# Shorter normalisation lead, moved loop bounds and fewer buffer-reuse waits in a software-pipelined GNN/GRU kernel

A Trainium2 kernel in raw Bass, reviewed for correctness before it was run.

## The reference

~~~python
import numpy as np
import jax
import jax.numpy as jnp
def _softmax(x, axis=-1):
    return jax.nn.softmax(x, axis=axis)
def _gelu(x):
    return jax.nn.gelu(x, approximate=True)
def _silu(x):
    return jax.nn.silu(x)
def _sigmoid(x):
    return jax.nn.sigmoid(x)
def _layernorm(x, axis=-1, eps=1e-05):
    m = jnp.mean(x, axis=axis, keepdims=True)
    v = jnp.var(x, axis=axis, keepdims=True)
    return (x - m) / jnp.sqrt(v + eps)
def _scatter_add(tgt, idx, src, axis=0):
    return tgt.at[idx].add(src)
def _segment_sum(src, seg, n):
    return jax.ops.segment_sum(src, seg, n)
kernel_name = 'mk_adj_preln_d1_adj_r2_cc79fe'
def setup_inputs(seed: int=0):
    np.random.seed(seed)
    _w = jnp.asarray
    def _rec_inputs():
        import jax
        import jax.numpy as jnp
        _gk = jax.random.key(seed)
        x = -0.0002928 + 1 * jax.random.normal(jax.random.fold_in(_gk, 1), (64, 128, 128), jnp.float32)
        _a = jax.random.bernoulli(jax.random.fold_in(_gk, 2), 0.0625, (64, 128, 128))
        adj = _a.astype(jnp.int32)
        return (x, adj)
    x, adj = _rec_inputs()
    def _L0_gnn_setup():
        import jax, jax.numpy as jnp
        import numpy as np
        OUT = 128
        NUM_LAYERS = 3
        def _gru_cell(inp, h, w_ih, w_hh, b_ih, b_hh):
            gi = inp @ w_ih.T + b_ih
            gh = h @ w_hh.T + b_hh
            i_r, i_z, i_n = jnp.split(gi, 3, axis=-1)
            h_r, h_z, h_n = jnp.split(gh, 3, axis=-1)
            r = jax.nn.sigmoid(i_r + h_r)
            z = jax.nn.sigmoid(i_z + h_z)
            n = jnp.tanh(i_n + r * h_n)
            return (1.0 - z) * n + z * h
        key = jax.random.key(seed)
        ks = jax.random.split(key, 8)
        B, N, D = (32, 256, 128)
        x = jax.random.normal(ks[0], (B, N, D), dtype=jnp.float32)
        adj = jax.random.randint(ks[1], (B, N, N), 0, 2, dtype=jnp.int32)
        s = 1.0 / np.sqrt(OUT)
        weight = jax.random.uniform(ks[2], (NUM_LAYERS, OUT, OUT), jnp.float32, -s, s)
        w_ih = jax.random.uniform(ks[3], (3 * OUT, OUT), jnp.float32, -s, s)
        w_hh = jax.random.uniform(ks[4], (3 * OUT, OUT), jnp.float32, -s, s)
        b_ih = jax.random.uniform(ks[5], (3 * OUT,), jnp.float32, -s, s)
        b_hh = jax.random.uniform(ks[6], (3 * OUT,), jnp.float32, -s, s)
        return {'x': x, 'adj': adj, 'weight': weight, 'w_ih': w_ih, 'w_hh': w_hh, 'b_ih': b_ih, 'b_hh': b_hh}
    _L0_gnn_all = _L0_gnn_setup()
    _L0_gnn_in = {k: v for k, v in _L0_gnn_all.items() if k in ('weight', 'w_ih', 'w_hh', 'b_ih', 'b_hh')}
    del _L0_gnn_all
    return {'x': x, 'adj': adj, 'L0_gnn_weight': _L0_gnn_in['weight'], 'L0_gnn_w_ih': _L0_gnn_in['w_ih'], 'L0_gnn_w_hh': _L0_gnn_in['w_hh'], 'L0_gnn_b_ih': _L0_gnn_in['b_ih'], 'L0_gnn_b_hh': _L0_gnn_in['b_hh']}
def reference(x, adj, L0_gnn_weight, L0_gnn_w_ih, L0_gnn_w_hh, L0_gnn_b_ih, L0_gnn_b_hh):
    import jax
    import jax.numpy as jnp
    def _L0_gnn_ref(x, adj, weight, w_ih, w_hh, b_ih, b_hh):
        import jax, jax.numpy as jnp
        import numpy as np
        OUT = 128
        NUM_LAYERS = 3
        def _gru_cell(inp, h, w_ih, w_hh, b_ih, b_hh):
            gi = inp @ w_ih.T + b_ih
            gh = h @ w_hh.T + b_hh
            i_r, i_z, i_n = jnp.split(gi, 3, axis=-1)
            h_r, h_z, h_n = jnp.split(gh, 3, axis=-1)
            r = jax.nn.sigmoid(i_r + h_r)
            z = jax.nn.sigmoid(i_z + h_z)
            n = jnp.tanh(i_n + r * h_n)
            return (1.0 - z) * n + z * h
        A = (adj != 0).astype(x.dtype)
        h = x
        L = weight.shape[0]
        for i in range(L):
            m = jnp.einsum('bnd,de->bne', h, weight[i])
            aggr = jnp.einsum('bst,bsd->btd', A, m)
            h = _gru_cell(aggr, h, w_ih, w_hh, b_ih, b_hh)
        return h
    h = jnp.maximum(_layernorm(x, axis=-1), 0.0)
    x = x + _L0_gnn_ref(h, adj, L0_gnn_weight, L0_gnn_w_ih, L0_gnn_w_hh, L0_gnn_b_ih, L0_gnn_b_hh)
    return x
_drawn_inputs = setup_inputs
def setup_inputs(seed=0):
    import zlib
    import numpy as np
    out = dict(_drawn_inputs(seed))
    spreads = {}
    factors = {}
    for name, (base, spread) in spreads.items():
        noise = np.random.default_rng([zlib.crc32(name.encode()), seed]).standard_normal(out[name].shape)
        drawn = base * np.exp(spread * noise) if base else spread * noise
        out[name] = jnp.asarray(drawn.astype(out[name].dtype))
    for name, factor in factors.items():
        out[name] = (out[name] * factor).astype(out[name].dtype)
    return out
~~~

## The kernel before

This version passed the check below.

~~~python
from contextlib import ExitStack
import concourse.bass as bass
from concourse import mybir
def gnn_residual_kernel(nc, x, adj, weight, w_ih, w_hh, b_ih, b_hh, out):
    f32, f32r, i32 = mybir.dt.float32, mybir.dt.float32r, mybir.dt.int32
    ALU = mybir.AluOpType
    ACT = mybir.ActivationFunctionType
    B, N, D = x.shape
    L = weight.shape[0]
    P = 128
    assert N == P and D == P and L == 3
    PER = 4
    COLS = PER * N
    GROUPS = B // PER
    EPS = 1e-5
    order = []
    for i in range(GROUPS + L - 1):
        order += [(l, i - l) for l in range(L) if 0 <= i - l < GROUPS]
    STEPS = len(order)
    at = {s: n for n, s in enumerate(order)}
    def transpose_slot(n):
        l, g = order[n]
        return max(n - 2, 0) if l == 0 else at[(l - 1, g)] + 2
    def aggregate_slot(n):
        return max(transpose_slot(n), n - 1)
    FIRST = 3 * L
    PERIOD = 2 * L
    ROUNDS = (STEPS - 8 - FIRST) // PERIOD
    AFTER = FIRST + ROUNDS * PERIOD
    LAST = STEPS + 2
    x_v = x.rearrange("b n d -> n b d")
    adj_v = adj.rearrange("b s t -> s b t")
    out_v = out.rearrange("b n d -> n b d")
    ctx = ExitStack()
    with ctx:
        def sb(name, shape, dt=f32):
            return ctx.enter_context(nc.sbuf_tensor(name, shape, dt))
        def sem(name):
            return ctx.enter_context(nc.semaphore(name))
        def layer_sems(name):
            return [sem(f"{name}_{l}") for l in range(L)]
        x_all = sb("x_all", [P, B * D])
        mask_all = sb("mask_all", [P, B * N], f32r)
        adj_raw = [sb(f"adj_raw{p}", [P, PER, N], i32) for p in range(2)]
        out_rows = [sb(f"out_rows{p}", [P, PER, D]) for p in range(2)]
        ident = sb("ident", [P, P])
        w_nat = sb("w_nat", [P, L, P])
        wih_nat = sb("wih_nat", [P, 3, P])
        whh_nat = sb("whh_nat", [P, 3, P])
        wT = sb("wT", [P, L, P])
        wihT = sb("wihT", [P, 3 * P])
        v_hi = [sb(f"v_hi{l}", [P, 3 * P], f32r) for l in range(L)]
        v_lo = [sb(f"v_lo{l}", [P, 3 * P], f32r) for l in range(L)]
        whh_hi = sb("whh_hi", [P, 3 * P], f32r)
        whh_lo = sb("whh_lo", [P, 3 * P], f32r)
        bi = sb("bi", [P, 3])
        bh = sb("bh", [P, 3])
        b_rz = sb("b_rz", [P, 2])
        half_power = sb("half_power", [P, PER])
        stats = [sb(f"stats{p}", [P, PER, 6]) for p in range(2)]
        mean_var = [sb(f"mean_var{p}", [P, PER, 2]) for p in range(2)]
        var_eps = [sb(f"var_eps{p}", [P, PER]) for p in range(2)]
        rstd = [sb(f"rstd{p}", [P, PER]) for p in range(2)]
        normed = sb("normed", [P, COLS])
        relu_nat = [sb(f"relu_nat{p}", [P, COLS]) for p in range(2)]
        nat_hi = [sb(f"nat_hi{l}", [P, COLS], f32r) for l in range(L)]
        nat_lo = [sb(f"nat_lo{l}", [P, COLS], f32r) for l in range(L)]
        g_hi = [sb(f"g_hi{l}", [P, COLS], f32r) for l in range(L)]
        g_lo = [sb(f"g_lo{l}", [P, COLS], f32r) for l in range(L)]
        h = [[sb(f"h{l}_{p}", [P, COLS]) for p in range(2)] for l in range(L + 1)]
        h_hi = [[sb(f"h_hi{l}_{p}", [P, COLS], f32r) for p in range(2)] for l in range(L)]
        h_lo = [[sb(f"h_lo{l}_{p}", [P, COLS], f32r) for p in range(2)] for l in range(L)]
        r_sb = [sb(f"r{l}", [P, COLS]) for l in range(L)]
        z_sb = [sb(f"z{l}", [P, COLS]) for l in range(L)]
        rh = [sb(f"rh{l}", [P, COLS]) for l in range(L)]
        n_sb = [sb(f"n{l}", [P, COLS]) for l in range(L)]
        zd = [sb(f"zd{l}", [P, COLS]) for l in range(L)]
        def bank(name):
            return ctx.enter_context(nc.psum_tensor(name, [P, COLS], f32))
        ps_t, ps_out, ps_g, ps_hn = bank("ps_t"), bank("ps_out"), bank("ps_g"), bank("ps_hn")
        ps_r, ps_in, ps_z, ps_w = bank("ps_r"), bank("ps_in"), bank("ps_z"), bank("ps_w")
        ps_whhT, ps_wihT, ps_wT, ps_v = ps_hn, ps_r, ps_in, [ps_z, ps_w, ps_out]
        x_loaded = [sem(f"x_loaded{p}") for p in range(2)]
        adj_loaded = [sem(f"adj_loaded{p}") for p in range(2)]
        stored = [sem(f"stored{p}") for p in range(2)]
        w_loaded, wih_loaded, whh_loaded, b_loaded = sem("w_loaded"), sem("wih_loaded"), sem("whh_loaded"), sem("b_loaded")
        ident_zero, ident_ready, power_ready = sem("ident_zero"), sem("ident_ready"), sem("power_ready")
        wT_made, wihT_made, whhT_made, v_made = sem("wT_made"), sem("wihT_made"), sem("whhT_made"), sem("v_made")
        wT_ready, wihT_ready, bias_ready = sem("wT_ready"), sem("wihT_ready"), sem("bias_ready")
        weights_hi, weights_lo = sem("weights_hi"), sem("weights_lo")
        bn_done, stats_done, var_done, rstd_done = sem("bn_done"), sem("stats_done"), sem("var_done"), sem("rstd_done")
        normed_done, relu_done, mask_done, h0_done = sem("normed_done"), sem("relu_done"), sem("mask_done"), sem("h0_done")
        transposed = layer_sems("transposed")
        nat_hi_done, nat_lo_done = layer_sems("nat_hi_done"), layer_sems("nat_lo_done")
        h_hi_done, h_lo_done = layer_sems("h_hi_done"), layer_sems("h_lo_done")
        aggregated = layer_sems("aggregated")
        g_hi_done, g_lo_done = layer_sems("g_hi_done"), layer_sems("g_lo_done")
        hn_made, r_made, in_made, z_made = (layer_sems(s) for s in ("hn_made", "r_made", "in_made", "z_made"))
        r_done, z_done, rh_done, pre_done = (layer_sems(s) for s in ("r_done", "z_done", "rh_done", "pre_done"))
        n_done, diff_done, zd_done, h_done = (layer_sems(s) for s in ("n_done", "diff_done", "zd_done", "h_done"))
        out_transposed, out_ready = sem("out_transposed"), sem("out_ready")
        class Step:
            def __init__(self, n, it):
                self.n, self.l, self.g0 = n, *order[n]
                self.it = it
                self.g = self.g0 + 2 * it
                self.parity = self.g0 % 2
                self.pair = self.g0 // 2 + it
                self.in_loop = not isinstance(it, int)
            def before(self):
                return Step(self.n - 1, self.it) if self.n else None
        def steps_in(slot_of, s, it):
            return [Step(n, it) for n in range(max(s - 3, 0), min(s + 6, STEPS)) if slot_of(n) == s]
        transpose_order = sorted(range(STEPS), key=lambda n: (transpose_slot(n), n))
        def transposed_before(st):
            i = transpose_order.index(st.n)
            return Step(transpose_order[i - 1], st.it) if i else None
        def norm_steps(s, it, lead):
            n = s + lead
            return [Step(n, it)] if (5 if lead > 3 else 2) < n < STEPS and order[n][0] == 0 else []
        def run_slots(eng, slot):
            for s in range(FIRST):
                slot(s, 0)
            with eng.Fori(0, ROUNDS) as it:
                for s in range(FIRST, FIRST + PERIOD):
                    slot(s, it)
            for s in range(AFTER, LAST):
                slot(s, 0)
        def gates(s, it):
            return [Step(s, it)] if 0 <= s < STEPS else []
        EARLY = [Step(at[(0, g)], 0) for g in range(3)]
        block = ctx.enter_context(nc.Block())
        @block.sync
        def _(sp):
            def load(g, p):
                sp.dma_start(x_all[:, bass.ts(g, COLS)].rearrange("n (b d) -> n b d", d=D),
                             x_v[:, bass.ts(g, PER), :]).then_inc(x_loaded[p], 16)
                sp.dma_start(adj_raw[p][:, :, :], adj_v[:, bass.ts(g, PER), :]).then_inc(adj_loaded[p], 16)
            def load_after(g, p):
                sp.wait_ge(stats_done, g + 1)
                sp.wait_ge(mask_done, g + 1)
                load(g + 2, p)
            def store(g, p):
                sp.wait_ge(out_ready, g + 1)
                sp.dma_start(out_v[:, bass.ts(g, PER), :], out_rows[p][:, :, :]).then_inc(stored[p], 16)
            STORES_BEHIND = 4
            for p in range(2):
                load(p, p)
            for g in range(STORES_BEHIND):
                load_after(g, g % 2)
            with sp.Fori(0, (GROUPS - 2 - STORES_BEHIND) // 2) as it:
                for p in range(2):
                    load_after(2 * it + (STORES_BEHIND + p), p)
                    store(2 * it + p, p)
            for g in range(GROUPS - 2 - STORES_BEHIND, GROUPS):
                store(g, g % 2)
            for p in range(2):
                sp.wait_ge(stored[p], 16 * (GROUPS // 2))
        @block.gpsimd
        def _(pool):
            pool.memset(ident[:, :], 0.0).then_inc(ident_zero, 1)
            pool.memset(half_power[:, :], -0.5).then_inc(power_ready, 1)
            pool.wait_ge(ident_zero, 1)
            pool.affine_select(out=ident[:, :], in_=ident[:, :], compare_op=ALU.not_equal, fill=1.0, base=0,
                               pattern=[[-1, P]], channel_multiplier=1).then_inc(ident_ready, 1)
            pool.wait_ge(power_ready, 1)
            def inverse_deviation(st):
                pool.wait_ge(var_done, st.g + 1)
                pool.tensor_tensor(rstd[st.parity][:, :], var_eps[st.parity][:, :], half_power[:, :], ALU.pow) \
                    .then_inc(rstd_done, 1)
            def first_nat_lo(st):
                pool.wait_ge(nat_hi_done[0], st.g + 1)
                if st.g0 or st.in_loop:
                    pool.wait_ge(aggregated[0], st.g)
                pool.tensor_tensor(nat_lo[0][:, :], relu_nat[st.parity][:, :], nat_hi[0][:, :].bitcast(f32),
                                   ALU.subtract).then_inc(nat_lo_done[0], 1)
            def difference(st):
                pool.wait_ge(n_done[st.l], st.g + 1)
                if st.l == 0:
                    pool.wait_ge(h0_done, st.g + 1)
                if st.g0 or st.in_loop:
                    pool.wait_ge(h_done[st.l], st.g)
                pool.tensor_tensor(zd[st.l][:, :], h[st.l][st.parity][:, :], n_sb[st.l][:, :], ALU.subtract) \
                    .then_inc(diff_done[st.l], 1)
            def update(st):
                pool.wait_ge(z_done[st.l], st.g + 1)
                pool.wait_ge(diff_done[st.l], st.g + 1)
                pool.tensor_tensor(zd[st.l][:, :], z_sb[st.l][:, :], zd[st.l][:, :], ALU.mult) \
                    .then_inc(zd_done[st.l], 1)
            def state_lo(st):
                pool.wait_ge(h_hi_done[st.l + 1], st.g + 1)
                if st.g0 >= 2 or st.in_loop:
                    pool.wait_ge(z_made[st.l + 1], st.g - 1)
                pool.tensor_tensor(h_lo[st.l + 1][st.parity][:, :], h[st.l + 1][st.parity][:, :],
                                   h_hi[st.l + 1][st.parity][:, :].bitcast(f32), ALU.subtract) \
                    .then_inc(h_lo_done[st.l + 1], 1)
            def slot(s, it):
                if s == 0:
                    for st in EARLY[:2]:
                        inverse_deviation(st)
                        first_nat_lo(st)
                    inverse_deviation(EARLY[2])
                for st in gates(s - 1, it):
                    difference(st)
                    update(st)
                for st in gates(s - 2, it):
                    if st.l < L - 1:
                        state_lo(st)
                for st in norm_steps(s, it, 5):
                    inverse_deviation(st)
                for st in norm_steps(s, it, 3):
                    first_nat_lo(st)
            run_slots(pool, slot)
        @block.scalar
        def _(act):
            act.dma_start(w_nat[:, :, :], weight.rearrange("l d e -> d l e")).then_inc(w_loaded, 16)
            act.dma_start(wih_nat[:, :, :], w_ih.rearrange("(c p) e -> p c e", p=P)).then_inc(wih_loaded, 16)
            act.dma_start(whh_nat[:, :, :], w_hh.rearrange("(c p) e -> p c e", p=P)).then_inc(whh_loaded, 16)
            with nc.allow_non_contiguous_dma(reason="two columns of biases"):
                act.dma_start(bi[:, :], b_ih.rearrange("(c p) -> p c", p=P)).then_inc(b_loaded, 16)
                act.dma_start(bh[:, :], b_hh.rearrange("(c p) -> p c", p=P)).then_inc(b_loaded, 16)
            act.wait_ge(wT_made, 1)
            act.copy(wT[:, :, :].rearrange("p l d -> p (l d)"), ps_wT[:, 0:L * P]).then_inc(wT_ready, 1)
            act.wait_ge(whhT_made, 1)
            act.copy(whh_hi[:, :], ps_whhT[:, 0:3 * P]).then_inc(weights_hi, 1)
            for l in range(L):
                act.wait_ge(v_made, l + 1)
                act.copy(v_hi[l][:, :], ps_v[l][:, 0:3 * P]).then_inc(weights_hi, 1)
            def first_nat_hi(st):
                act.wait_ge(relu_done, st.g + 1)
                if st.g0 or st.in_loop:
                    act.wait_ge(aggregated[0], st.g)
                act.copy(nat_hi[0][:, :], relu_nat[st.parity][:, :]).then_inc(nat_hi_done[0], 1)
            def transposed_hi(st):
                act.wait_ge(transposed[st.l], st.g + 1)
                if st.l == 0:
                    if st.g0 >= 2 or st.in_loop:
                        act.wait_ge(z_made[0], st.g - 1)
                        act.wait_ge(diff_done[0], st.g - 1)
                    act.copy(h_hi[0][st.parity][:, :], ps_t[:, :]).then_inc(h_hi_done[0], 1)
                    act.copy(h[0][st.parity][:, :], ps_t[:, :]).then_inc(h0_done, 1)
                else:
                    if st.g0 or st.in_loop:
                        act.wait_ge(aggregated[st.l], st.g)
                    act.copy(nat_hi[st.l][:, :], ps_t[:, :]).then_inc(nat_hi_done[st.l], 1)
            def aggregate_hi(st):
                act.wait_ge(aggregated[st.l], st.g + 1)
                if st.g0 or st.in_loop:
                    act.wait_ge(z_made[st.l], st.g)
                act.copy(g_hi[st.l][:, :], ps_g[:, :]).then_inc(g_hi_done[st.l], 1)
            def reset_gate(st):
                act.wait_ge(r_made[st.l], st.g + 1)
                if st.g0 or st.in_loop:
                    act.wait_ge(rh_done[st.l], st.g)
                act.activation(r_sb[st.l][:, :], ps_r[:, :], ACT.Sigmoid, bias=b_rz[:, 0:1]).then_inc(r_done[st.l], 1)
            def update_gate(st):
                act.wait_ge(z_made[st.l], st.g + 1)
                if st.g0 or st.in_loop:
                    act.wait_ge(zd_done[st.l], st.g)
                act.activation(z_sb[st.l][:, :], ps_z[:, :], ACT.Sigmoid, bias=b_rz[:, 1:2]).then_inc(z_done[st.l], 1)
            def candidate(st):
                act.wait_ge(pre_done[st.l], st.g + 1)
                if st.g0 or st.in_loop:
                    act.wait_ge(h_done[st.l], st.g)
                act.activation(n_sb[st.l][:, :], rh[st.l][:, :], ACT.Tanh, bias=bi[:, 2:3]).then_inc(n_done[st.l], 1)
            def state_hi(st):
                act.wait_ge(h_done[st.l], st.g + 1)
                if st.g0 >= 2 or st.in_loop:
                    act.wait_ge(z_made[st.l + 1], st.g - 1)
                act.copy(h_hi[st.l + 1][st.parity][:, :], h[st.l + 1][st.parity][:, :]).then_inc(h_hi_done[st.l + 1], 1)
            def slot(s, it):
                if s == 0:
                    for st in EARLY[:2]:
                        first_nat_hi(st)
                    act.wait_ge(bias_ready, 1)
                for st in gates(s - 1, it):
                    update_gate(st)
                for st in steps_in(transpose_slot, s, it):
                    transposed_hi(st)
                own = [st for st in steps_in(aggregate_slot, s, it) if st.n == s]
                for st in own:
                    aggregate_hi(st)
                for st in gates(s, it):
                    reset_gate(st)
                for st in gates(s - 1, it):
                    if st.l < L - 1:
                        state_hi(st)
                for st in steps_in(aggregate_slot, s, it):
                    if st.n > s:
                        aggregate_hi(st)
                for st in gates(s, it):
                    candidate(st)
                for st in norm_steps(s, it, 3):
                    first_nat_hi(st)
            run_slots(act, slot)
        @block.vector
        def _(dve):
            def mask_and_statistics(st):
                dve.wait_ge(x_loaded[st.parity], 16 * (st.pair + 1))
                for b in range(PER):
                    ins = dve.bn_stats(stats[st.parity][:, b, :], x_all[:, bass.ds(st.g * COLS + b * D, D)])
                ins.then_inc(bn_done, 1)
                dve.wait_ge(adj_loaded[st.parity], 16 * (st.pair + 1))
                dve.wait_ge(bn_done, st.g + 1)
                dve.tensor_scalar(mask_all[:, bass.ts(st.g, COLS)],
                                  adj_raw[st.parity][:, :, :].rearrange("s b t -> s (b t)"),
                                  0, None, ALU.not_equal).then_inc(mask_done, 1)
                for b in range(PER):
                    ins = dve.bn_aggr(mean_var[st.parity][:, b, :], stats[st.parity][:, b, :])
                ins.then_inc(stats_done, 1)
                dve.wait_ge(stats_done, st.g + 1)
                dve.tensor_scalar(var_eps[st.parity][:, :], mean_var[st.parity][:, :, 1], EPS, None, ALU.add) \
                    .then_inc(var_done, 1)
            def normalise(st):
                dve.wait_ge(rstd_done, st.g + 1)
                for b in range(PER):
                    ins = dve.tensor_scalar(normed[:, b * D:(b + 1) * D], x_all[:, bass.ds(st.g * COLS + b * D, D)],
                                            mean_var[st.parity][:, b, 0:1], rstd[st.parity][:, b:b + 1],
                                            ALU.subtract, ALU.mult)
                ins.then_inc(normed_done, 1)
                dve.wait_ge(normed_done, st.g + 1)
                if st.g0 >= 2 or st.in_loop:
                    dve.wait_ge(nat_lo_done[0], st.g - 1)
                    dve.wait_ge(transposed[0], st.g - 1)
                dve.tensor_scalar(relu_nat[st.parity][:, :], normed[:, :], 0.0, None, ALU.max).then_inc(relu_done, 1)
            def transposed_lo(st):
                if st.l == 0:
                    dve.wait_ge(h0_done, st.g + 1)
                    dve.tensor_tensor(h_lo[0][st.parity][:, :], ps_t[:, :], h_hi[0][st.parity][:, :].bitcast(f32),
                                      ALU.subtract).then_inc(h_lo_done[0], 1)
                else:
                    dve.wait_ge(nat_hi_done[st.l], st.g + 1)
                    dve.tensor_tensor(nat_lo[st.l][:, :], ps_t[:, :], nat_hi[st.l][:, :].bitcast(f32),
                                      ALU.subtract).then_inc(nat_lo_done[st.l], 1)
            def aggregate_lo(st):
                dve.wait_ge(g_hi_done[st.l], st.g + 1)
                dve.tensor_tensor(g_lo[st.l][:, :], ps_g[:, :], g_hi[st.l][:, :].bitcast(f32), ALU.subtract) \
                    .then_inc(g_lo_done[st.l], 1)
            def reset_product(st):
                dve.wait_ge(hn_made[st.l], st.g + 1)
                dve.wait_ge(r_done[st.l], st.g + 1)
                if st.g0 or st.in_loop:
                    dve.wait_ge(n_done[st.l], st.g)
                dve.scalar_tensor_tensor(out=rh[st.l][:, :], in0=ps_hn[:, :], scalar=bh[:, 2:3], in1=r_sb[st.l][:, :],
                                         op0=ALU.add, op1=ALU.mult).then_inc(rh_done[st.l], 1)
            def candidate_input(st):
                dve.wait_ge(in_made[st.l], st.g + 1)
                dve.wait_ge(rh_done[st.l], st.g + 1)
                dve.tensor_tensor(rh[st.l][:, :], ps_in[:, :], rh[st.l][:, :], ALU.add).then_inc(pre_done[st.l], 1)
            def new_state(st):
                dve.wait_ge(zd_done[st.l], st.g + 1)
                if st.g0 >= 2 or st.in_loop:
                    if st.l < L - 1:
                        dve.wait_ge(diff_done[st.l + 1], st.g - 1)
                        dve.wait_ge(h_lo_done[st.l + 1], st.g - 1)
                        dve.wait_ge(transposed[st.l + 1], st.g - 1)
                    else:
                        dve.wait_ge(out_transposed, st.g - 1)
                dve.tensor_tensor(h[st.l + 1][st.parity][:, :], n_sb[st.l][:, :], zd[st.l][:, :], ALU.add) \
                    .then_inc(h_done[st.l], 1)
            def residual(st):
                dve.wait_ge(out_transposed, st.g + 1)
                if st.g0 >= 2 or st.in_loop:
                    dve.wait_ge(stored[st.parity], 16 * st.pair)
                dve.tensor_tensor(out_rows[st.parity][:, :, :].rearrange("n b d -> n (b d)"), ps_out[:, :],
                                  x_all[:, bass.ts(st.g, COLS)], ALU.add).then_inc(out_ready, 1)
            mask_and_statistics(EARLY[0])
            normalise(EARLY[0])
            dve.wait_ge(wihT_made, 1)
            dve.tensor_copy(wihT[:, :], ps_wihT[:, 0:3 * P]).then_inc(wihT_ready, 1)
            dve.wait_ge(weights_hi, 1)
            dve.tensor_tensor(whh_lo[:, :], ps_whhT[:, 0:3 * P], whh_hi[:, :].bitcast(f32), ALU.subtract) \
                .then_inc(weights_lo, 1)
            dve.wait_ge(b_loaded, 32)
            dve.tensor_tensor(b_rz[:, :], bi[:, 0:2], bh[:, 0:2], ALU.add).then_inc(bias_ready, 1)
            for l in range(L):
                dve.wait_ge(weights_hi, l + 2)
                dve.tensor_tensor(v_lo[l][:, :], ps_v[l][:, 0:3 * P], v_hi[l][:, :].bitcast(f32), ALU.subtract) \
                    .then_inc(weights_lo, 1)
            def slot(s, it):
                if s == 0:
                    for st in EARLY[1:]:
                        mask_and_statistics(st)
                        normalise(st)
                for st in steps_in(transpose_slot, s, it):
                    transposed_lo(st)
                for st in steps_in(aggregate_slot, s, it):
                    if st.n == s:
                        aggregate_lo(st)
                for st in norm_steps(s, it, 5):
                    mask_and_statistics(st)
                for st in norm_steps(s, it, 4):
                    normalise(st)
                for st in gates(s - 1, it):
                    new_state(st)
                for st in gates(s, it):
                    reset_product(st)
                    candidate_input(st)
                for st in steps_in(aggregate_slot, s, it):
                    if st.n > s:
                        aggregate_lo(st)
                for st in gates(s - 2, it):
                    if st.l == L - 1:
                        residual(st)
            run_slots(dve, slot)
        @block.tensor
        def _(pe):
            def transpose4(dst, src):
                for b in range(PER):
                    ins = pe.transpose(dst[:, b * P:(b + 1) * P], src[:, b * P:(b + 1) * P], ident[:, :])
                return ins
            def transpose_state(st):
                if st.l == 0:
                    src = relu_nat[st.parity]
                    pe.wait_ge(relu_done, st.g + 1)
                else:
                    src = h[st.l][st.parity]
                    pe.wait_ge(h_done[st.l - 1], st.g + 1)
                last = transposed_before(st)
                if last and last.l == 0:
                    pe.wait_ge(h_lo_done[0], last.g + 1)
                elif last:
                    pe.wait_ge(nat_lo_done[last.l], last.g + 1)
                transpose4(ps_t, src).then_inc(transposed[st.l], 1)
            def transpose_out(st):
                pe.wait_ge(h_done[L - 1], st.g + 1)
                if st.g0 or st.in_loop:
                    pe.wait_ge(out_ready, st.g)
                transpose4(ps_out, h[L][st.parity]).then_inc(out_transposed, 1)
            def aggregate(st):
                pe.wait_ge(nat_hi_done[st.l], st.g + 1)
                pe.wait_ge(nat_lo_done[st.l], st.g + 1)
                if st.l == 0:
                    pe.wait_ge(mask_done, st.g + 1)
                last = st.before()
                if last:
                    pe.wait_ge(g_lo_done[last.l], last.g + 1)
                for b in range(PER):
                    cols = slice(b * P, (b + 1) * P)
                    mask = mask_all[:, bass.ds(st.g * COLS + b * N, N)]
                    pe.matmul(ps_g[:, cols], nat_hi[st.l][:, cols], mask, start=True, stop=False)
                    ins = pe.matmul(ps_g[:, cols], nat_lo[st.l][:, cols], mask, start=False, stop=True)
                ins.then_inc(aggregated[st.l], 1)
            def product(ps, w_hi, w_lo, gate, a_hi, a_lo, start, stop):
                cols = slice(gate * P, (gate + 1) * P)
                pe.matmul(ps[:, :], w_hi[:, cols], a_hi[:, :], start=start, stop=False)
                pe.matmul(ps[:, :], w_hi[:, cols], a_lo[:, :], start=False, stop=False)
                return pe.matmul(ps[:, :], w_lo[:, cols], a_hi[:, :], start=False, stop=stop)
            def state_part(st, ps, gate, stop):
                return product(ps, whh_hi, whh_lo, gate, h_hi[st.l][st.parity], h_lo[st.l][st.parity], True, stop)
            def aggregate_part(st, ps, gate, start):
                return product(ps, v_hi[st.l], v_lo[st.l], gate, g_hi[st.l], g_lo[st.l], start, True)
            def hidden_candidate(st):
                pe.wait_ge(h_hi_done[st.l], st.g + 1)
                pe.wait_ge(h_lo_done[st.l], st.g + 1)
                last = st.before()
                if last:
                    pe.wait_ge(rh_done[last.l], last.g + 1)
                state_part(st, ps_hn, 2, True).then_inc(hn_made[st.l], 1)
            def reset(st):
                last = st.before()
                if last:
                    pe.wait_ge(r_done[last.l], last.g + 1)
                state_part(st, ps_r, 0, False)
                pe.wait_ge(g_hi_done[st.l], st.g + 1)
                pe.wait_ge(g_lo_done[st.l], st.g + 1)
                aggregate_part(st, ps_r, 0, False).then_inc(r_made[st.l], 1)
            def input_candidate(st):
                last = st.before()
                if last:
                    pe.wait_ge(pre_done[last.l], last.g + 1)
                aggregate_part(st, ps_in, 2, True).then_inc(in_made[st.l], 1)
            def update(st):
                last = st.before()
                if last:
                    pe.wait_ge(z_done[last.l], last.g + 1)
                state_part(st, ps_z, 1, False)
                aggregate_part(st, ps_z, 1, False).then_inc(z_made[st.l], 1)
            pe.wait_ge(ident_ready, 1)
            pe.wait_ge(w_loaded, 16)
            for l in range(L):
                ins = pe.transpose(ps_wT[:, l * P:(l + 1) * P], w_nat[:, l, :], ident[:, :])
            ins.then_inc(wT_made, 1)
            pe.wait_ge(wih_loaded, 16)
            for c in range(3):
                ins = pe.transpose(ps_wihT[:, c * P:(c + 1) * P], wih_nat[:, c, :], ident[:, :])
            ins.then_inc(wihT_made, 1)
            pe.wait_ge(whh_loaded, 16)
            for c in range(3):
                ins = pe.transpose(ps_whhT[:, c * P:(c + 1) * P], whh_nat[:, c, :], ident[:, :])
            ins.then_inc(whhT_made, 1)
            pe.wait_ge(wT_ready, 1)
            pe.wait_ge(wihT_ready, 1)
            for l in range(L):
                pe.matmul(ps_v[l][:, 0:3 * P], wT[:, l, :], wihT[:, :], start=True, stop=True).then_inc(v_made, 1)
            def slot(s, it):
                if s == 0:
                    transpose_state(EARLY[0])
                    aggregate(EARLY[0])
                    pe.wait_ge(weights_lo, L + 1)
                for st in steps_in(transpose_slot, s, it):
                    if st.n:
                        transpose_state(st)
                for st in gates(s - 2, it):
                    if st.l == L - 1:
                        transpose_out(st)
                for st in steps_in(aggregate_slot, s, it):
                    if st.n == s and st.n:
                        aggregate(st)
                for st in gates(s, it):
                    hidden_candidate(st)
                    reset(st)
                for st in steps_in(aggregate_slot, s, it):
                    if st.n > s:
                        aggregate(st)
                for st in gates(s, it):
                    input_candidate(st)
                    update(st)
            run_slots(pe, slot)
_INS = ["x", "adj", "L0_gnn_weight", "L0_gnn_w_ih", "L0_gnn_w_hh", "L0_gnn_b_ih", "L0_gnn_b_hh"]
_OUTS = [((64, 128, 128), "float32")]
def kernel(**inputs):
    import numpy as _np
    import concourse.bacc as _bacc
    from concourse import mybir as _mybir
    from concourse.bass_utils import run_bass_kernel_spmd as _run
    nc = _bacc.Bacc("TRN2", target_bir_lowering=False, num_devices=1)
    arrays, args = {}, []
    for name in _INS:
        a = _np.ascontiguousarray(inputs[name])
        arrays[f"in_{name}_dram"] = a
        args.append(nc.dram_tensor(f"in_{name}_dram", a.shape, _mybir.dt.from_np(a.dtype), kind="ExternalInput").ap())
    for i, (shape, dtype) in enumerate(_OUTS):
        dt = _mybir.dt.from_np(_np.dtype(dtype))
        args.append(nc.dram_tensor(f"out_{i}_dram", shape, dt, kind="ExternalOutput").ap())
    gnn_residual_kernel(nc, *args)
    r = _run(nc, [arrays], core_ids=[0])
    return r.results[0]["out_0_dram"]
~~~

## The change

The schedule brings the layer-norm work for a group closer to its use: statistics and inverse deviation move from five steps ahead to four, and normalisation from four to three. The steady-state loop now starts at slot 11 and still runs five rounds, so the peeled prologue and epilogue cover the irregular steps. Waits in `state_lo` and `new_state` that other waits already imply are dropped, which leaves fewer semaphore operations on Pool and DVE.

~~~diff
--- before.py
+++ after.py
@@ -22,11 +22,11 @@
         l, g = order[n]
         return max(n - 2, 0) if l == 0 else at[(l - 1, g)] + 2
     def aggregate_slot(n):
         return max(transpose_slot(n), n - 1)
-    FIRST = 3 * L
+    FIRST = 3 * L + 2
     PERIOD = 2 * L
-    ROUNDS = (STEPS - 8 - FIRST) // PERIOD
+    ROUNDS = (STEPS - 7 - FIRST) // PERIOD
     AFTER = FIRST + ROUNDS * PERIOD
     LAST = STEPS + 2
     x_v = x.rearrange("b n d -> n b d")
     adj_v = adj.rearrange("b s t -> s b t")
@@ -188,10 +188,8 @@
                 pool.tensor_tensor(zd[st.l][:, :], z_sb[st.l][:, :], zd[st.l][:, :], ALU.mult) \
                     .then_inc(zd_done[st.l], 1)
             def state_lo(st):
                 pool.wait_ge(h_hi_done[st.l + 1], st.g + 1)
-                if st.g0 >= 2 or st.in_loop:
-                    pool.wait_ge(z_made[st.l + 1], st.g - 1)
                 pool.tensor_tensor(h_lo[st.l + 1][st.parity][:, :], h[st.l + 1][st.parity][:, :],
                                    h_hi[st.l + 1][st.parity][:, :].bitcast(f32), ALU.subtract) \
                     .then_inc(h_lo_done[st.l + 1], 1)
             def slot(s, it):
@@ -205,9 +203,9 @@
                     update(st)
                 for st in gates(s - 2, it):
                     if st.l < L - 1:
                         state_lo(st)
-                for st in norm_steps(s, it, 5):
+                for st in norm_steps(s, it, 4):
                     inverse_deviation(st)
                 for st in norm_steps(s, it, 3):
                     first_nat_lo(st)
             run_slots(pool, slot)
@@ -348,15 +346,8 @@
                 dve.wait_ge(rh_done[st.l], st.g + 1)
                 dve.tensor_tensor(rh[st.l][:, :], ps_in[:, :], rh[st.l][:, :], ALU.add).then_inc(pre_done[st.l], 1)
             def new_state(st):
                 dve.wait_ge(zd_done[st.l], st.g + 1)
-                if st.g0 >= 2 or st.in_loop:
-                    if st.l < L - 1:
-                        dve.wait_ge(diff_done[st.l + 1], st.g - 1)
-                        dve.wait_ge(h_lo_done[st.l + 1], st.g - 1)
-                        dve.wait_ge(transposed[st.l + 1], st.g - 1)
-                    else:
-                        dve.wait_ge(out_transposed, st.g - 1)
                 dve.tensor_tensor(h[st.l + 1][st.parity][:, :], n_sb[st.l][:, :], zd[st.l][:, :], ALU.add) \
                     .then_inc(h_done[st.l], 1)
             def residual(st):
                 dve.wait_ge(out_transposed, st.g + 1)
@@ -386,11 +377,11 @@
                     transposed_lo(st)
                 for st in steps_in(aggregate_slot, s, it):
                     if st.n == s:
                         aggregate_lo(st)
-                for st in norm_steps(s, it, 5):
+                for st in norm_steps(s, it, 4):
                     mask_and_statistics(st)
-                for st in norm_steps(s, it, 4):
+                for st in norm_steps(s, it, 3):
                     normalise(st)
                 for st in gates(s - 1, it):
                     new_state(st)
                 for st in gates(s, it):
~~~

## The check

The check is the build for the chip, then a run in the instruction-level simulator with its race detector on. The run must end, and the outputs must be finite and agree with the reference within bounds. The ways it can end:

A. it passes
B. a data race: two accesses to the same memory (SBUF, PSUM or DRAM) that nothing orders, a PSUM bank conflict among them
C. a semaphore race: a wait that different increments can meet, or an increment or clear that is not ordered with a wait and can change what the wait sees
D. deadlock or hang: instructions wait on each other for ever, whether the build finds the cycle, the simulator stops, or the run times out
E. NaN or inf turns up in an output or on the way
F. wrong values: finite, but they differ from the reference by more than the check allows
G. a read of memory that was never written or still holds another tile's data, or an access out of bounds
H. the build refuses the kernel: no space, an operand or instruction that the hardware rules do not allow, or a check of the builder such as low-precision accumulation
I. the chip stops the program with an error

## The review, before the run

**Schedule numbers.** There are 16 groups and 48 steps. `order` begins (0,0), (0,1), (1,0), (0,2), (1,1), (2,0), so `order[3]` is (0,2). `FIRST` = 11, `ROUNDS` = 30 // 6 = 5, `AFTER` = 41, `LAST` = 50. The last trip covers slots 35 to 40 and looks ahead at most to n = 44. The irregular steps (n ≤ 5 and n ≥ 45) stay out of the loop body. Safe.

**Removed waits in `new_state`.** It still waits `zd_done(l,g)`.
- Pool produces that after `difference(l+1,g-2)` and `state_lo(l,g-2)` in its own order. For l = 0, `difference` is at slot 3g-4, `state_lo` at 3g-7 and the update at 3g-2.
- The update waits `z_done`, which follows `z_made` on PE. That comes after the transpose of (l+1,g-2), or after `transpose_out(2,g-2)` at slot 3g+1 against 3g+5.
- The edges (0,2) against (1,0), and (2,15) against (2,13), hold too.

**Removed wait in `state_lo`.** It waits `h_hi_done`, and ACT's `state_hi` has already waited for the same `z_made` count. Safe.

**Statistics at lead 4.** `norm_steps` uses threshold 5 when `lead > 3`, so the first are n = 6, 9, 12 in slots 2, 5, 8, then 15 and 18 per trip. `EARLY` covers groups 0 to 2, so each group gets exactly one `mask_and_statistics` and one `inverse_deviation`. No cycle: Pool's `inverse_deviation` runs one slot before the DVE `normalise` that needs it.

**Normalisation at lead 3.** This is the least trusted place. `norm_steps` tests `(5 if lead > 3 else 2) < n`, so lead 3 has threshold 2. That suits `first_nat_hi` and `first_nat_lo`, whose prologue handles only `EARLY[:2]`. DVE's prologue runs `mask_and_statistics` and `normalise` for `EARLY[1:]`, which includes group 2. In slot 0, `norm_steps(0, it, 3)` gives n = 3, which is (0,2) again. Group 2 is therefore normalised twice. At the old lead 4, slot 0 gave n = 4, so n = 3 was never reached and this did not happen.

Consequences, with counts:
- After the first group-2 pass `normed_done` = 3 and `relu_done` = 3. The second pass rewrites `normed` and then waits `normed_done >= 3`, which is already met. The max reads `normed` with nothing ordering it after those writes. The Trainium skill's VectorE page says a same-engine read-after-write is not made safe by program order, and this kernel guards its other such pairs.
- The second max rewrites `relu_nat[0]`, guarded only by `nat_lo_done[0] >= 1` and `transposed[0] >= 1`. PE's slot-1 transpose of group 2 waits `relu_done >= 3` and `h_lo_done[0] >= 2`. Both were incremented before the duplicate, so that PE read and the DVE write are unordered.
- Both counters stay one ahead for ever. For every later group, `dve.wait_ge(normed_done, st.g + 1)` is met before that group's own writes finish.
- PE's `pe.wait_ge(relu_done, st.g + 1)` is met by the previous group. In steady state its other wait, `nat_lo_done[2]`, comes from `transposed_lo` at the head of DVE slot n-3, ahead of `normalise` in the same slot. So the transpose of `relu_nat` is not ordered after its write.
- ACT's `first_nat_hi` is still covered, because `candidate(s)` waits `pre_done`, which DVE raises after `normalise` in that slot. Pool follows through `nat_hi_done`.

**Hang.** The surplus increments only release waits early, and the duplicate's own waits are all met. Sync's loads and stores keep their counts.

**Values.** The duplicate writes the same numbers, and likely timing puts DVE ahead of PE. Wrong output is less likely to appear first than a report from the race detector.

**Space, dtypes, PSUM.** Unchanged from the passing version.

Chances: A 5%, B 84%, C 3%, D 2%, E 1%, F 3%, G 1%, H 1%, I 0%.

Forecast: B

## The result

The version failed with a data race.

~~~text
RaceCondition: Single-core race (core 0)
READ(normed) without proper synchronization with prior op WRITE(normed) which is DVE instruction #55, but this READ is only synchronized with DVE instructions through #52.
Prior Instruction I-957 : DVE TensorScalarPtr wait:S[rstd_done]>=3 out=[dt.float32@normed_set:[[512, 128], [1, 128]]] in=[dt.float32@x_all_set+1024:[[8192, 128], [1, 128]], dt.float32@mean_var0_set:[[8, 128], [1, 1]], dt.float32@rstd0_set:[[4, 128], [1, 1]]] op0=AluOpType.subtract reverse0=False op1=AluOpType.mult reverse1=False apply_transpose=False is_tensor_scalar_addr=False is_scalar_tensor_tensor=False is_tensor_tensor_scan=False negate_second_output=False 
Current Instruction I-964 : DVE TensorScalarPtr wait:S[transposed_0]>=1 out=[dt.float32@relu_nat0_set:[[512, 128], [1, 512]]] in=[dt.float32@normed_set:[[512, 128], [1, 512]], 0] op0=AluOpType.max reverse0=False op1=AluOpType.bypass reverse1=False apply_transpose=False is_tensor_scalar_addr=False is_scalar_tensor_tensor=False is_tensor_tensor_scan=False negate_second_output=False  update:S[relu_done]++1
~~~

## The repair

A later version passed the same check. Against the failing version:

~~~diff
--- before.py
+++ after.py
@@ -115,9 +115,9 @@
         def transposed_before(st):
             i = transpose_order.index(st.n)
             return Step(transpose_order[i - 1], st.it) if i else None
-        def norm_steps(s, it, lead):
+        def first_steps(s, it, lead, done):
             n = s + lead
-            return [Step(n, it)] if (5 if lead > 3 else 2) < n < STEPS and order[n][0] == 0 else []
+            return [Step(n, it)] if n < STEPS and order[n][0] == 0 and order[n][1] >= done else []
         def run_slots(eng, slot):
             for s in range(FIRST):
                 slot(s, 0)
@@ -204,9 +204,9 @@
                 for st in gates(s - 2, it):
                     if st.l < L - 1:
                         state_lo(st)
-                for st in norm_steps(s, it, 4):
+                for st in first_steps(s, it, 4, 3):
                     inverse_deviation(st)
-                for st in norm_steps(s, it, 3):
+                for st in first_steps(s, it, 3, 2):
                     first_nat_lo(st)
             run_slots(pool, slot)
         @block.scalar
@@ -288,7 +288,7 @@
                         aggregate_hi(st)
                 for st in gates(s, it):
                     candidate(st)
-                for st in norm_steps(s, it, 3):
+                for st in first_steps(s, it, 3, 2):
                     first_nat_hi(st)
             run_slots(act, slot)
         @block.vector
@@ -378,9 +378,9 @@
                 for st in steps_in(aggregate_slot, s, it):
                     if st.n == s:
                         aggregate_lo(st)
-                for st in norm_steps(s, it, 4):
+                for st in first_steps(s, it, 4, 3):
                     mask_and_statistics(st)
-                for st in norm_steps(s, it, 3):
+                for st in first_steps(s, it, 3, 3):
                     normalise(st)
                 for st in gates(s - 1, it):
                     new_state(st)
~~~

## Why

**The fault.** The change moved the DVE call to `for st in norm_steps(s, it, 3):` before `normalise(st)`. `norm_steps` picks its lower bound from the lead: `(5 if lead > 3 else 2) < n < STEPS`. At lead 4 the bound was 5; at lead 3 it is 2. In slot 0 that gives n = 3, and `order[3]` is (0,2), so group 2 qualifies. The same slot has already run `for st in EARLY[1:]:` with `normalise(st)`, and `EARLY` holds groups 0 to 2. Group 2 is normalised twice.

**Counting to the message.** DVE instructions in code order, without waits:

- Group 0: 4 `bn_stats`, 1 mask, 4 `bn_aggr`, 1 `var_eps` (#1–10), then 4 writes of `normed` (#11–14) and the max (#15).
- Weight setup: `wihT`, `whh_lo`, `b_rz`, three `v_lo` (#16–21).
- Slot 0, group 1: #22–36. Group 2, first pass: statistics #37–46, `normed` #47–50, max #51.
- `transposed_lo` for (0,0) and (0,1): #52 and #53. `aggregate_lo` for (0,0): #54.
- Duplicate of group 2: `normed` #55–58, max #59.

The tool's #55 is thus the duplicate's b = 0 write. Its operands agree: `x_all_set+1024` is 2 × 512, the parity buffers are `mean_var0_set` and `rstd0_set`, and `rstd_done` >= 3 is `st.g + 1`.

The reader is the duplicate's max. It executes `dve.wait_ge(normed_done, st.g + 1)`, which is >= 3. The last write of the first pass (#50) already raised that count to 3, so the wait orders nothing after #50.

The "#52" also follows. `transposed_lo` for (0,1) waits `h0_done` >= 2. ACT reaches that after `transposed[0]` >= 2, and PE raised that only after `h_lo_done[0]` >= 1, which is #52. The other waits of the max, `nat_lo_done[0]` >= 1 and `transposed[0]` >= 1, prove nothing later. So the read of `normed` is unordered with #55.

**Later effects.** By the code, `normed_done` and `relu_done` would stay one ahead. From group 3 on, the max's wait would be met before that group's own writes, and PE's `relu_done` wait would be met a group early. The run stopped at the first report, so none of this was shown.

**The repair.** The curing line is `for st in first_steps(s, it, 3, 3):` before `normalise(st)`, together with the test `order[n][1] >= done`. Group 2 is skipped because 2 < 3. Each of the 16 groups now increments `normed_done` and `relu_done` once, so `st.g + 1` again means that group's own writes. This removes the cause; it does not merely silence the report.

The other rewritten calls select the same steps as before. `first_steps(s, it, 4, 3)` starts at n = 6, and `first_steps(s, it, 3, 2)` starts at n = 3 for `first_nat_hi` and `first_nat_lo`, whose prologue handles only `EARLY[:2]`.

The repair leaves `FIRST`, `ROUNDS` and the deleted waits of `state_lo` and `new_state` as they were in the failing version, and it passes. They have nothing to do with this failure.

**Not settled.** Whether any output value would have been wrong was not run.

## On a chip

The duplicate by itself rewrites `normed` and `relu_nat` with the same numbers, so the reported pair need not corrupt anything. The surplus count is the danger: by the code, later groups' max and PE's transposes could read before the data is written, and the Trainium skill's VectorE page says the drain between Vector instructions does not make a same-engine read-after-write safe, with stale reads measured between two consecutive instructions that had no semaphore between them. Whether the timing here would actually yield stale data is not shown.

## The review in hindsight

The review named the cause, the failing pair and the letter. The deciding step was to evaluate `norm_steps` at the new lead with real numbers, "In slot 0, `norm_steps(0, it, 3)` gives n = 3, which is (0,2) again", and to compare that with the prologue's `EARLY[1:]`. It then compared the count already reached with the wait: "waits `normed_done >= 3`, which is already met". That is exactly the access pair in the report.

It also cleared the deleted waits and the new loop bounds by tracing other waits and slot order. The passing repair keeps both as they were, which supports that judgement.

One remark had no backing: "likely timing puts DVE ahead of PE" rests on no line or figure. The choice of B does not need it, since the unordered pairs stand without it.

## What to carry to other kernels

When a lead or offset in a software pipeline changes, recompute which steps the selecting helper returns in the first slots and compare them with what the prologue already did. Look for conditions that use the offset itself to stand for "already done", since two callers with the same offset can have different prologues. A step that runs twice adds a surplus increment, and every later `wait_ge(sem, g + 1)` on that counter can then be met one increment too early, so count increments per group, not only in total.
